# A change to a kernel

A Trainium2 kernel in raw Bass. Each change is traced through the code before it is run; then its result is given, and at the end why.

## The inputs

The reference program's inputs, by name, type and shape:

~~~text
L0_attn_x: float32 [8, 512, 256]
L0_attn_wq: float32 [64, 256]
L0_attn_wk: float32 [64, 256]
L0_attn_wv: float32 [64, 256]
L0_attn_wo: float32 [256, 64]
L0_ffn_gate_w: float32 [8, 256]
L0_ffn_wg: float32 [8, 256, 352]
L0_ffn_wu: float32 [8, 256, 352]
L0_ffn_wd: float32 [8, 352, 256]
L0_ffn_swg: float32 [256, 704]
L0_ffn_swu: float32 [256, 704]
L0_ffn_swd: float32 [704, 256]
L1_attn_Wq: float32 [256, 256]
L1_attn_bq: float32 [256]
L1_attn_Wk: float32 [256, 256]
L1_attn_bk: float32 [256]
L1_attn_Wv: float32 [256, 256]
L1_attn_bv: float32 [256]
L1_attn_Wp: float32 [256, 256]
L1_attn_bp: float32 [256]
L1_ffn_W1: float32 [8, 256, 1024]
L1_ffn_W2: float32 [8, 1024, 256]
L1_ffn_Wg: float32 [256, 8]
L1_ffn_bg: float32 [8]
~~~

## The kernel

This version passes the check below. Parts that the changes do not touch are left out, as marked.

~~~python
import itertools
from contextlib import ExitStack
import concourse.bass as bass
from concourse import mybir
F32 = mybir.dt.float32
F32R = mybir.dt.float32r
BF16 = mybir.dt.bfloat16
I32 = mybir.dt.int32
ALU = mybir.AluOpType
ACT = mybir.ActivationFunctionType
AX = mybir.AxisListType
P = 128
B, N, E = 8, 512, 256
TPB = N // P
NT = B * TPB
EC = E // P
D0 = 64
NX = 8
TOP = (2, 1)
INTER = 352
SI = 704
HID = 1024
NBLK = (NT * TOP[0] + NX - 1, NT * TOP[1] + NX - 1)
NBLK0, NBLK1 = NBLK
H, DH = 16, 16
G = 4
NG = H // G
ROWS_H = 3 * DH
ROWS_S, ROWS_T = 2 * ROWS_H, 2 * ROWS_H + 4
SLOTS = 4
EPS = 1e-5
# ... lines 32 to 37 stand in the diff
CH = 4
BEGIN, LEAD, LAST_STAGE = (0, 1, 2, 4, 6, 8, 10, 12), 10, 10
BM = B - 2
MIX_STEPS = LEAD + NC * BM + 2
# ... lines 42 to 55 left out
PLACES_AT = [range(at + 5, at + 7) if b + 1 == LIST_B[0] else range(at + 5, at + 8) for b, at in enumerate(GATE_AT)]
# ... lines 57 to 114 left out
def build(nc, a, out):
    ctx = ExitStack()
    with ctx:
        def sb(name, shape, dt=F32):
            return ctx.enter_context(nc.sbuf_tensor(name, shape, dt))
        def sem(name):
            return ctx.enter_context(nc.semaphore(name))
        X = sb("X", [P, NT, E])
        ARENA = 32768
        arena_at = nc.sbuf_base
        arena = sb("arena", [P, ARENA])
# ... lines 126 to 132 left out
        work = sb("work", [P, 8192])
        ident = sb("ident", [P, P])
        before = sb("before", [P, P])
# ... lines 136 to 155 left out
        blk_expert = sb("blk_expert", [P, 2, NBLK0], I32)
# ... lines 157 to 160 left out
        token_of = sb("token_of", [P, 2, NBLK0], I32)
        token_out = sb("token_out", [P, NBLK1], I32)
        small = sb("small", [P, 12, NT])
        normed = [nc.dram_tensor(f"normed{l}", [NT * P, E], F32, kind="Internal").ap() for l in range(2)]
        resid = nc.dram_tensor("resid", [NT * P, E], F32, kind="Internal").ap()
        results = nc.dram_tensor("results", [NBLK0 * P, E], F32, kind="Internal").ap()
        strips = nc.dram_tensor("strips", [2, 2, H // 2, 3, DH, N], F32, kind="Internal").ap()
        psum = ctx.enter_context(nc.psum_tensor("psum", [P, 8, 512], F32))
        def carve(t, at, *shape):
            n = 1
            for s in shape:
                n *= s
            v = t[:, at:at + n]
            names = "abcd"[:len(shape)]
            if len(shape) > 1:
# ... lines 176 to 182 stand in the diff
        sdn = carve(arena, 20224, NC, E)
        xnT_all = carve(arena, 21760, B, EC, N)
        w_kv = carve(arena, 29952, EC, 2 * D0)
        w_q = carve(arena, 30208, EC, D0)
        w_o = arena[0:D0, 30336:30336 + E]
        en_sb = carve(arena, 30592, 2, D0)
        qT_sb = carve(arena, 30720, 4, N)
        w_qkv = carve(arena, 30720, EC, 3 * E)
        w_p = carve(arena, 30720 + 1536, EC, E)
        first_got = carve(arena, 11840, 2 * TPB, E)
        v32 = carve(arena, 9792, 2, TPB, H, 2 * DH)
        pT_slots = [carve(arena, at, G, 3 * P) for at in (15616, 17152, 18688, 27904, 20224)]
        c_got = carve(arena, 8768, 4, E)
        w1_now = [carve(arena, at, EC, HID) for at in (23808, 27904)]
        w2_now = [carve(arena, at, HC, E) for at in (21760, 25856)]
        hT1 = carve(arena, 9792, 2, HID)
        xr1 = carve(arena, 8768, 4, E)
        xs1 = carve(arena, 13888, 3, E)
# ... lines 201 to 210 left out
        best, pick, rank, slot1 = (carve(arena, 15472 + TPB * i, TPB) for i in range(4))
        place_i = carve(arena, 15488, 2, TPB).bitcast(I32)
        block_row = carve(arena, 15496, NB1)
        found = [carve(arena, 15496 + NB1 * (1 + i), NB1) for i in range(2)]
        n_int, slot_int = n_tokens.bitcast(I32), slot1.bitcast(I32)
        ends = carve(work, 4512, NB1, NX)
        which = carve(work, 4512 + NB1 * NX, NB1)
        one_r = [carve(arena, 6144 + i * CH * P // 2, CH * P // 2).bitcast(BF16)
                 .rearrange("p (t r) -> p t r", t=CH) for i in range(NT // CH)]
        one_b = [carve(work, 4512 + NB1 * (NX + 1) + i * CH * 3 * NB1 // 2, CH * 3 * NB1 // 2).bitcast(BF16)
                 .rearrange("p (t k b) -> p t k b", t=CH, k=3) for i in range(NT // CH)]
        assert 4512 + NB1 * (NX + 1) + NT // CH * CH * 3 * NB1 // 2 <= 5632
        xn = carve(work, 0, 2, TPB, E)
        xnT = carve(work, 2048, 2, EC, N)
        kv_sb = carve(work, 4096, 2, TPB, 2 * D0)
        sil = carve(work, 5120, 2, N)
        ew_sb = carve(work, 6144, 2, E)
        aT_s = carve(work, 6656, 3, N)
# ... lines 229 to 236 stand in the diff
        oT2 = carve(work, 7168, EC, N)
        mx = small[:, 0:4, :].rearrange("p a b -> p (a b)").rearrange("p (s t h) -> p s t h", s=2, t=TPB)
        restart1 = small[:, 6:8, :].rearrange("p a b -> p (a b)")[:, 0:NX * (TPB + 1)]
        rec = small[:, 4, 0:TPB * G].rearrange("p (t g) -> p t g", t=TPB)
        x_in = a["x"].rearrange("b (t p) c -> p b t c", p=P)
        out_rows = out.rearrange("b n c -> (b n) c")
        heads = lambda v: v.rearrange("p (h d) -> p h d", d=DH)
        scale = (3.0 / D0) ** 0.5
# ... lines 245 to 252 stand in the diff
        xrow_got = [sem(f"xrow_got{i}") for i in range(4)]
        rows_got = [sem(f"rows_got{i}") for i in range(3)]
        result_kept = [sem(f"result_kept{i}") for i in range(3)]
        qk_placed = [sem(f"qk_placed{i}") for i in range(SLOTS)]
        strips_kept = [sem(f"strips_kept{i}") for i in range(2)]
        gathered = [sem(f"gathered{i}") for i in range(2 * TPB)]
        out_kept = [sem(f"out_kept{i}") for i in range(3)]
        bank_full = [sem(f"bank_full{i}") for i in range(8)]
        (stats_made, mv_made, veps_made, rstd_made, xn_made, xnT_act, xnT_dve, kv_made, q_made, en_made, ew_made,
         a_added, s_added, logits_made, sil_made, aTs_made, route_step, exp_made, hot_made, pieces_made) = (
            sem(n) for n in (
                "stats_made", "mv_made", "veps_made", "rstd_made", "xn_made", "xnT_act", "xnT_dve", "kv_made", "q_made",
# ... lines 265 to 272 stand in the diff
                "picked", "counted", "so_far_made", "placed", "pick_step", "scored", "experts_listed", "list_set", "one_hot_made",
                "rows_hot", "ones_made", "tokens_found", "tokens_listed"))
        (pads_zeroed, key_pads_made, pads_made, moe_added, bias_added, v_made, hi_made, lo_made, maxima_placed,
         mx_made, maxima_made, p_exped, p_masked, less_made, shift_made, oT_made, rec_made, o_made, oT2_act, oT2_dve, proj_added) = (
            sem(n) for n in (
# ... lines 278 to 280 left out
        aTs_read, pieces_read, count_made, masks_zeroed, token_step = (
            sem(n) for n in ("aTs_read", "pieces_read", "count_made", "masks_zeroed", "token_step"))
        block = ctx.enter_context(nc.Block())
        done, bank_of, in_bank = {}, {}, {}
        fills = [0] * 8
        def emptied(kind, *k):
            if kind == "turn":
                norm, b, c = k
                return (xnT_act, xnT_dve)[c], NORM[norm, b] + 1
            if kind == "gate":
# ... lines 291 to 300 left out
            if kind == "out":
                b, h = k
                return a_added, 2 * b + h + 1
            if kind == "up":
                b, c, u = k
                return (sil_made, aTs_made)[u], b * NC + c + 1
            if kind == "y":
                return s_added, k[0] + 1
            if kind == "counts":
                return route_step, SLOTS_AT
            if kind == "invert":
                return tokens_made, 1
            if kind == "ranks":
                return counted, k[0] + 1
            if kind == "list":
                return tokens_listed, k[0] + 1
            if kind == "rows":
# ... lines 318 to 327 stand in the diff
                u, i, hd = k
                return mx_made, (u * TPB + i) * G + hd + 1
            if kind == "again":
                return p_exped, exps_before(*k) + 1
            if kind == "maxima":
                return maxima_placed, G // 2 * (k[0] + 1)
            if kind == "values":
                return oT_made, k[0] + 1
            if kind == "o":
                return o_made, k[0] + 1
            if kind == "qk":
                return lo_made, qk_number(*k) + 1
            if kind == "v":
                b, t = k
                return v_made, TPB * b + t + 1
            if kind == "project":
                b, c = k
                return (oT2_act, oT2_dve)[c], b + 1
            if kind == "residual":
                b, half = k
                return proj_added, 2 * b + half + 1
            if kind == "up1":
                return h_made, k[0] + 1
            if kind == "down1":
                return y_made[1], k[0] + 1
            raise KeyError(kind)
        def fill(e, key, bk):
            if bk in in_bank:
                e.wait_ge(*emptied(*in_bank[bk]))
            fills[bk] += 1
            in_bank[bk], bank_of[key], done[key] = key, bk, (bank_full[bk], fills[bk])
        turns = {}
        def next_of(ring):
            n = turns.get(ring, 0)
            turns[ring] = n + 1
            return ring[n % len(ring)]
# ... lines 364 to 367 left out
        T_RING = (5, 4)
# ... lines 369 to 394 left out
        HOT_AT, SLOTS_AT, SLOT_AT, EXPERT_AT = 17, 33, 39, 42
# ... lines 396 to 404 left out
        def pe_turn_batch(e, norm, b, ring, halves=range(EC)):
            s = xn_slot(norm, b)
            e.wait_ge(xn_made, NORM[norm, b] + 1)
            for c in halves:
# ... lines 409 to 412 left out
                m.then_inc(bank_full[bk], 1)
        def pe_gate(e, l, b, src, norm, ring):
# ... lines 415 to 422 left out
            m.then_inc(bank_full[bk], 1)
        def pe_qkv0(e, b, ring):
# ... lines 425 to 428 left out
            if b == 0:
                e.wait_ge(wa_loaded, 16 * 5)
# ... lines 431 to 436 left out
            m.then_inc(bank_full[bk], 1)
# ... lines 438 to 441 left out
            m.then_inc(bank_full[bk], 1)
        def pe_energy(e, b, ring):
# ... lines 444 to 449 left out
            m.then_inc(bank_full[bk], 1)
        def pe_fold(e, b, ring):
# ... lines 452 to 454 left out
            e.matmul(psum[0:D0, bk, 0:E], en_sb[0:D0, b % 2, :], w_o, start=True, stop=True).then_inc(bank_full[bk], 1)
        def pe_out0(e, b, ring):
            e.wait_ge(ew_made, b + 1)
            e.wait_ge(q_made, b + 1)
            for h in range(TPB // 2):
# ... lines 460 to 465 left out
                m.then_inc(bank_full[bk], 1)
        def pe_shared_up(e, b, c, ring, halves=range(2)):
            w = SC[c]
            pair = next_of(ring)
            if c == 0 and halves[0] == 0:
                e.wait_ge(xnT_act, NORM[1, b] + 1)
                e.wait_ge(xnT_dve, NORM[1, b] + 1)
                if b == 0:
                    e.wait_ge(sh_loaded, 16 * 6)
            if c == NC - 1:
# ... lines 476 to 481 left out
                m.then_inc(bank_full[bk], 1)
                return
            for u in halves:
# ... lines 485 to 489 left out
                m.then_inc(bank_full[bk], 1)
        def pe_shared_down(e, b, c, banks):
# ... lines 492 to 496 left out
            for t in range(TPB):
                m = e.matmul(psum[:, banks[t // 2], (t % 2) * E:(t % 2 + 1) * E], aT_s[0:w, q, t * P:(t + 1) * P], sdn[0:w, c, :],
                             start=(c == 0 and t % 2 == 0), stop=(c == NC - 1 and t % 2 == 1), skip_group_check=True)
                if c == NC - 1 and t % 2 == 1:
                    m.then_inc(bank_full[banks[t // 2]], 1)
                elif c < NC - 1 and t == TPB - 1:
                    m.then_inc(aTs_read, 1)
        def pe_counts(e, ring):
            bk = next_of(ring)
            fill(e, ("counts",), bk)
            e.wait_ge(route_step, HOT_AT)
            flat = route_tiles["eq"].rearrange("p t x -> p (t x)")
            e.matmul(psum[:, bk, 0:256], before[:, :], flat, start=True, stop=True)
            e.matmul(psum[:, bk, 256:512], ones[:, :], flat, start=True, stop=True).then_inc(bank_full[bk], 1)
        def pe_piece(e, n, ring):
# ... lines 512 to 521 left out
            if n == last:
                m.then_inc(bank_full[bk], 1)
# ... lines 524 to 557 left out
        def pe_turn_rows(e, l, b, xs, bk):
            fill(e, ("rows", l, b), bk)
            e.wait_ge(rows_got[b % 3], 16 * (b // 3 + 1 + (ROWS_BEFORE[b % 3] if l else 0)))
            for c in range(EC):
                m = e.transpose(psum[:, bk, c * P:(c + 1) * P], xs[:, b % 3, c * P:(c + 1) * P], ident[:, :])
            m.then_inc(bank_full[bk], 1)
        ROWS_BEFORE = [len(range(i, NBLK0, 3)) for i in range(3)]
# ... lines 565 to 573 stand in the diff
                if b >= 0:
                    bk = next_of(o_ring)
                    fill(e, ("down0", b), bk)
# ... lines 577 to 610 stand in the diff
            w = hi_key - lo_key
            if i == 0 and half == 0:
                e.wait_ge(qk_placed[slot], 16 * PLACED * (u // SLOTS + 1))
            for k in range(2):
                hd = 2 * half + k
                if k == 0 or w > 2 * P:
                    bk = next_of(s_ring(u))
                    fill(e, ("scores", u, i, hd), bk)
                    at = 0
                else:
                    at = w
                    bank_of["scores", u, i, hd] = bk
                    done["scores", u, i, hd] = done["scores", u, i, hd - 1]
                    in_bank[bk] = ("scores", u, i, hd)
                m = e.matmul(psum[:, bk, at:at + w], qT[0:ROWS_S, slot, half, i * P:(i + 1) * P],
                             kz[slot][0:ROWS_S, hd, lo_key:hi_key], start=True, stop=True)
                if k == 1 or w > 2 * P:
                    m.then_inc(bank_full[bk], 1)
        def pe_again(e, u, j, half):
# ... lines 630 to 634 left out
            for k in range(2):
# ... lines 636 to 646 left out
                if k == 1 or w > 2 * P:
                    m.then_inc(bank_full[bk], 1)
        def pe_maxima(e, u, ring):
# ... lines 650 to 655 left out
            m.then_inc(bank_full[bk], 1)
        def pe_values(e, u, ring):
# ... lines 658 to 667 left out
            m.then_inc(bank_full[bk], 1)
        def pe_out_rows(e, u, ring):
# ... lines 670 to 674 left out
            m.then_inc(bank_full[bk], 1)
        def pe_qk(e, b, c, i, k, ring):
            xs = NORM[2, b] % 2
            if k == 0:
                if c == 0 and i == 0:
                    e.wait_ge(xnT_act, NORM[2, b] + 1)
                    e.wait_ge(xnT_dve, NORM[2, b] + 1)
                    if b == 0:
                        e.wait_ge(wc_loaded, 16 * 2)
# ... lines 684 to 687 left out
            if k == EC - 1:
                m.then_inc(bank_full[bk], 1)
        def pe_v(e, b, t, ring):
# ... lines 691 to 696 left out
            m.then_inc(bank_full[bk], 1)
        def pe_project(e, b, c, ring):
# ... lines 699 to 703 left out
            m.then_inc(bank_full[bk], 1)
        def pe_residual(e, b, half, t, ring):
# ... lines 706 to 714 left out
            if t == 1:
                m.then_inc(bank_full[bk], 1)
        def pe_ranks(e, b, ring):
# ... lines 718 to 723 left out
            if b + 1 in LIST_B:
                m = e.matmul(psum[:, bk, n:n + NX], ones[:, :], sums[:, :, TPB], start=False, stop=True,
                             skip_group_check=True)
            m.then_inc(bank_full[bk], 1)
        def pe_list(e, i, ring):
# ... lines 729 to 736 left out
            m.then_inc(bank_full[bk], 1)
        def pe_up1(e, k, u):
            e.wait_ge(xsT_made[1], k + 1)
# ... lines 740 to 747 left out
            m.then_inc(bank_full[bk], 1)
        def pe_down1(e, k, ring):
            bk = next_of(ring)
            fill(e, ("down1", k), bk)
            e.wait_ge(h_made, k + 1)
# ... lines 753 to 756 left out
            m.then_inc(bank_full[bk], 1)
# ... lines 758 to 822 left out
        def act_turned(e, norm, b, dst):
            e.wait_ge(*done["turn", norm, b, 0])
            e.activation(dst, psum[:, bank_of["turn", norm, b, 0], :], ACT.Copy).then_inc(xnT_act, 1)
# ... lines 826 to 834 left out
        def act_mix(e):
            e.dma_start(w_kv, a["wkvT"].rearrange("(c p) n -> p c n", p=P)).then_inc(wa_loaded, 16)
            e.dma_start(w_q, a["wqT"].rearrange("(c p) n -> p c n", p=P)).then_inc(wa_loaded, 16)
            e.dma_start(w_o, a["woT"]).then_inc(wa_loaded, 16)
            for l, n in enumerate(("gate0T", "gate1")):
                e.dma_start(w_gate[:, l, :, :], a[n].rearrange("(c p) n -> p c n", p=P)).then_inc(wa_loaded, 16)
            for dst, n, w in ((b_v, "bv", E), (b_p, "bp", E), (b_gate, "bg", NX)):
                e.dma_start(dst[:, :], a[n].rearrange("(o n) -> o n", o=1).broadcast_to([P, w])).then_inc(bias_loaded, 16)
            e.dma_start(b_qk[:, :, :].rearrange("p i c -> p (i c)"), a["bqkT"]).then_inc(bias_loaded, 16)
            for s in range(MIX_STEPS):
# ... lines 845 to 858 left out
                for b in due(s, 3):
# ... lines 860 to 862 left out
                    e.activation(kv_sb[:, b % 2, :, :], psum[:, bank_of["kv", b], :], ACT.Copy).then_inc(kv_made, 1)
# ... lines 864 to 868 left out
                if s == ROUTED_AT:
                    e.wait_ge(route_step, 2)
                    e.activation(route_tiles["sc"], route_tiles["lg"], ACT.Exp).then_inc(exp_made, 1)
        def act_silu(e, b, c):
# ... lines 873 to 875 left out
            e.wait_ge(*done["up", b, c, 0])
            at = SC[c] if c == NC - 1 else 0
            e.activation(sil[0:SC[c], n % 2, :], psum[at:at + SC[c], bank_of["up", b, c, 0], :],
# ... lines 879 to 885 stand in the diff
            for s in range(NBLK0 + 5):
# ... lines 887 to 899 stand in the diff
                e.wait_ge(result_kept[i], 16 * len(range(i, NBLK0, 3)))
            for s in range(FIRST_STEP, LAST_STEP):
                for k in blocks_at(s, ROWS_AT, 1):
# ... lines 903 to 911 left out
                for u, _ in unit(s, VALUES_AT + 1, 1):
# ... lines 913 to 915 left out
                    e.activation(oT, psum[:, bank_of["values", u], :], ACT.Copy).then_inc(oT_made, 1)
# ... lines 917 to 920 left out
                for b, _ in batch(s, 28):
# ... lines 922 to 924 left out
                    e.activation(oT2[:, 0, :], psum[:, bank_of["project", b, 0], :], ACT.Copy).then_inc(oT2_act, 1)
# ... lines 926 to 970 left out
        def act_high(e, b, c, i):
            if EC * b + c > 0:
                e.wait_ge(strips_kept[i], 16 * KEPT * (EC * b + c))
            if qk_number(b, c, i) == 0:
                e.wait_ge(bias_loaded, 16 * 4)
# ... lines 976 to 978 left out
        def act_hidden1(e, k):
            if k >= 2:
                e.wait_ge(*done["down1", k - 2])
            e.wait_ge(*done["up1", k, 1])
            e.activation(hT1[:, k % 2, :], psum[:, UP_BANK[k % 2]:UP_BANK[k % 2] + 2, :].rearrange("p a n -> p (a n)"),
                         ACT.Gelu_apprx_tanh).then_inc(h_made, 1)
# ... lines 985 to 994 left out
        def dve_scale(e, norm, b):
# ... lines 996 to 1003 left out
            if norm >= 2:
                e.tensor_scalar(less[:, s], mv[:, s, 0], -1.0, None, ALU.mult).then_inc(less_made, 1)
# ... lines 1006 to 1019 left out
        def dve_turned(e, norm, b, dst):
            e.wait_ge(*done["turn", norm, b, 1])
            e.tensor_copy(dst, psum[:, bank_of["turn", norm, b, 1], :]).then_inc(xnT_dve, 1)
# ... lines 1023 to 1027 left out
        def dve_consts(e):
# ... lines 1029 to 1036 left out
            e.tensor_scalar(descending[:, :], blk_no[:, 0:NX], -1.0, float(NX), ALU.mult, ALU.add).then_inc(consts_made, 1)
        def dve_mix(e):
            dve_consts(e)
            finder = dve_find(e)
            for s in range(MIX_STEPS):
# ... lines 1042 to 1062 left out
                for b in due(s, 3):
# ... lines 1064 to 1066 left out
                    e.tensor_copy(qT_sb[0:D0, b % 4, :], psum[0:D0, bank_of["q0", b], :]).then_inc(q_made, 1)
# ... lines 1068 to 1085 left out
        def dve_hidden(e, b, c):
# ... lines 1087 to 1095 left out
            e.tensor_tensor(aT_s[0:w, n % 3, :], sil[0:w, n % 2, :], psum[0:w, bank_of["up", b, c, 1], :],
                            ALU.mult).then_inc(aTs_made, 1)
# ... lines 1098 to 1106 left out
        def dve_route(e):
# ... lines 1108 to 1112 left out
            def then(instruction):
                n_route[0] += 1
                instruction.then_inc(route_step, 1)
                e.wait_ge(route_step, n_route[0])
# ... lines 1117 to 1213 left out
        def dve_invert(e):
# ... lines 1215 to 1217 left out
            for j in range(TOP[0]):
                ints = [part[:, i, :].bitcast(I32) for i in range(2)]
                e.wait_ge(route_step, SLOT_AT)
                e.tensor_scalar(ints[0], slot_of[:, j, :], P - 1, None, ALU.bitwise_and)
                e.tensor_scalar(ints[1], slot_of[:, j, :], P.bit_length() - 1, None,
                                ALU.arith_shift_right).then_inc(part_made, 1)
                e.wait_ge(part_made, 2 * j + 1)
                e.tensor_copy(part[:, 2:4, :], part[:, 0:2, :].bitcast(I32)).then_inc(part_made, 1)
                e.wait_ge(part_made, 2 * j + 2)
                for q in range(NT // CH):
# ... lines 1228 to 1239 left out
                    e.tensor_scalar(hot_b[s][:, :, 1, :], hot_b[s][:, :, 2, :], row_no[:, 0:1], None,
                                    ALU.mult).then_inc(pieces_made, 1)
# ... lines 1242 to 1250 left out
            e.scalar_tensor_tensor(f[1], tile_no, float(P), f[0], ALU.mult, ALU.add).then_inc(token_step, 1)
            e.wait_ge(token_step, 2)
            e.tensor_copy(token_of[:, 0, 0:NBLK0], f[1]).then_inc(tokens_made, 1)
# ... lines 1254 to 1271 left out
        def dve_pick(e, b):
            wide = lambda v: v.rearrange("p (t o) -> p t o", o=1).broadcast_to([P, TPB, NX])
            each = lambda v: v.rearrange("p (o x) -> p o x", o=1).broadcast_to([P, TPB, NX])
            if b == 0:
                e.wait_ge(bias_loaded, 16 * 4)
# ... lines 1277 to 1289 left out
            e.tensor_tensor_scan(sums.rearrange("p x t -> p (x t)"), restart1, chosen.rearrange("p x t -> p (x t)"), 0.0, ALU.mult, ALU.add).then_inc(picked, 1)
# ... lines 1291 to 1331 left out
        def dve_list_piece(e, i, n):
# ... lines 1333 to 1352 left out
            e.tensor_scalar(row, one, row_no[:, 0:1], None, ALU.mult).then_inc(ones_made, 1)
        def dve_tokens(e, i):
# ... lines 1355 to 1360 left out
            e.scalar_tensor_tensor(f[1], tile_no, float(P), f[0], ALU.mult, ALU.add).then_inc(tokens_found, 1)
            e.wait_ge(tokens_found, 4 * i + 2)
            e.tensor_copy(token_of[:, 1, first:first + n], f[1])
            e.scalar_tensor_tensor(f[0], one, -float(PAD), f[1], ALU.mult, ALU.add).then_inc(tokens_found, 1)
# ... lines 1365 to 1368 left out
        def dve_result(e, k):
            if k >= 3:
                e.wait_ge(out_kept[k % 3], 16 * (k // 3))
            e.wait_ge(xrow_got[k % 4], 16 * (k // 4 + 1))
            e.wait_ge(*done["down1", k])
            e.tensor_tensor(y1[:, k % 3, :], psum[:, bank_of["down1", k], 0:E], xr1[:, k % 4, :],
# ... lines 1375 to 1400 stand in the diff
            routing = [(at, dve_pick(e, b)) for b, at in enumerate(PICK_AT)]
            routing += [(at, dve_places(e, b)) for b, at in enumerate(PLACES_AT)]
            routing += [(at, dve_list(e, i)) for i, at in enumerate(LIST_AT)]
            for s in range(FIRST_STEP, LAST_STEP):
# ... lines 1405 to 1414 left out
                for b, _ in batch(s, 29):
# ... lines 1416 to 1418 left out
                    e.tensor_copy(oT2[:, 1, :], psum[:, bank_of["project", b, 1], :]).then_inc(oT2_dve, 1)
# ... lines 1420 to 1469 left out
        def dve_add_fetched(e, t, j):
            src, got, n = got_slot(t, j)
# ... lines 1472 to 1475 left out
            e.wait_ge(got, n)
            e.scalar_tensor_tensor(X[:, t, :], src, top_w[:, j, t:t + 1], X[:, t, :], ALU.mult,
                                   ALU.add).then_inc(moe_added, 1)
        def dve_v(e, b, t):
            if t == 0:
# ... lines 1481 to 1483 left out
                if b == 0:
                    e.wait_ge(bias_loaded, 16 * 4)
# ... lines 1486 to 1503 left out
        def dve_maxima(e, u):
# ... lines 1505 to 1510 left out
            e.tensor_scalar(high, m_in, -1.0, None, ALU.mult).then_inc(maxima_made, 1)
            e.wait_ge(maxima_made, 2 * u + 1)
            e.scalar_tensor_tensor(low, m_in, -1.0, high.bitcast(F32), ALU.mult, ALU.subtract).then_inc(maxima_made, 1)
        def dve_out_rows(e, u):
# ... lines 1515 to 1523 left out
            e.tensor_tensor(o[:, :, G * DH * g:G * DH * (g + 1)].rearrange("p t (h d) -> p t h d", h=G), v[:, :, :, 0:DH],
                            rec.rearrange("p t (h i) -> p t h i", i=1).broadcast_to([P, TPB, G, DH]),
                            ALU.mult).then_inc(o_made, 1)
        def dve_residual(e, b, half):
            t0 = b * TPB + 2 * half
            e.wait_ge(bias_added, b + 1)
            e.wait_ge(*done["residual", b, half])
            e.tensor_tensor(X[:, t0:t0 + 2, :].rearrange("p t c -> p (t c)"), X[:, t0:t0 + 2, :].rearrange("p t c -> p (t c)"),
                            psum[:, bank_of["residual", b, half], :], ALU.add).then_inc(proj_added, 1)
# ... lines 1533 to 1537 left out
        def pool_consts(e):
            e.memset(minus_half[:, :], -0.5)
            e.memset(ident[:, :], 0.0).then_inc(ident_made, 1)
# ... lines 1541 to 1555 left out
        def pool_scale(e, norm, b):
# ... lines 1557 to 1559 left out
            if norm >= 2:
                e.wait_ge(less_made, norm_number(norm, b) + 1)
                e.wait_ge(rstd_made, NORM[norm, b] + 1)
                e.tensor_tensor(shift[:, s], less[:, s], rstd[:, s], ALU.mult).then_inc(shift_made, 1)
# ... lines 1564 to 1569 left out
        def pool_experts0(e):
            e.wait_ge(tokens_made, 1)
# ... lines 1572 to 1580 left out
        def pool_fetch(e, t, j):
            dst, got, _ = got_slot(t, j)
            if t == 0 and j == 0:
                for i in range(3):
                    e.wait_ge(result_kept[i], 16 * len(range(i, NBLK0, 3)))
                e.wait_ge(*done["down0", NBLK0 - 1])
# ... lines 1587 to 1589 left out
            e.indirect_dma_start(out=dst, out_offset=None, in_=results,
                                 in_offset=bass.IndirectOffsetOnAxis(ap=slot_of[:, j, t:t + 1], axis=0)
                                 ).then_inc(got, 16)
# ... lines 1593 to 1610 left out
        def pool_attention(e):
            for s in range(FIRST_STEP, LAST_STEP):
                for b, _ in batch(s, -12):
                    t0 = b * TPB
                    e.wait_ge(xn_made, NORM[2, b] + 1)
                    if b == 0:
                        e.wait_ge(bias_loaded, 16 * 4)
# ... lines 1618 to 1620 left out
                for u, j in unit(s, AGAIN_AT, 4):
# ... lines 1622 to 1626 left out
                    if j < TPB - 1:
                        m = e.affine_select(out=pT(u, j)[:, :, w - P:w], in_=pT(u, j)[:, :, w - P:w], compare_op=ALU.is_ge,
                                            fill=0.0, base=0, pattern=[[0, G], [-1, P]], channel_multiplier=1)
# ... lines 1630 to 1684 left out
        def sp_place(e, u):
            slot, m, h0 = u % SLOTS, u // 2, G * (u % 2)
# ... lines 1687 to 1699 left out
        def sp_first_weights(e, k):
# ... lines 1701 to 1706 left out
            if k >= 2:
                e.wait_ge(*done["up1", k - 2, 1])
            x = e.value_load(blk_expert[0:1, 1, k:k + 1], min_val=0, max_val=NX - 1)
            e.dma_start(w1_now[k % 2].rearrange("p c n -> p (c n)"),
                        a["w1"][bass.ds(x, 1), :, :].rearrange("x p n -> p (x n)")).then_inc(w1_got[k % 2], 16)
        def sp_second_weights(e, k):
            if k < 2:
                e.wait_ge(*done["again", (NU - 4, NU - 2)[k], TPB - 1, G - 1])
            else:
                e.wait_ge(*done["down1", k - 2])
# ... lines 1717 to 1722 stand in the diff
            for i, n in enumerate(("swg", "swu")):
                w, at = SC[NC - 1], (NC - 1) * P
                cols = a[n].rearrange("(c p) n -> p c n", p=P)
                e.dma_start(sgu[:, :, i, :], cols[:, :, 0:at]).then_inc(sh_loaded, 16)
# ... lines 1727 to 1736 stand in the diff
            for b in range(B):
                keep_normed(e, 0, b)
            for b in range(B - 4, B):
                e.wait_ge(*done["out", b, 1])
            e.dma_start(w_qkv, a["wqkvT"].rearrange("(c p) n -> p c n", p=P)).then_inc(wc_loaded, 16)
            e.dma_start(w_p, a["wpT"].rearrange("(c p) n -> p c n", p=P)).then_inc(wc_loaded, 16)
# ... lines 1743 to 1749 stand in the diff
                for first in (-5, -4):
                    for u, _ in unit(s, first, 1):
                        if u % 2 == (first == -5):
                            sp_place(e, u)
# ... lines 1754 to 1768 left out
def kernel(**inputs):
    import numpy as np
    import concourse.bacc as bacc
    from concourse.bass_utils import run_bass_kernel_spmd
    g = {k: np.asarray(v) for k, v in inputs.items()}
    arrays = {
        "x": g["L0_attn_x"],
        "wkvT": np.concatenate([g["L0_attn_wk"], g["L0_attn_wv"]]).T,
# ... lines 1777 to 1783 stand in the diff
        "wpT": g["L1_attn_Wp"].T, "bp": g["L1_attn_bp"],
        "w1": g["L1_ffn_W1"].reshape(NX, EC, P, HID).transpose(0, 2, 1, 3).reshape(NX, P, EC * HID),
        "w2": g["L1_ffn_W2"].reshape(NX, HC, P, E).transpose(0, 2, 1, 3).reshape(NX, P, HC * E), "gate1": g["L1_ffn_Wg"], "bg": g["L1_ffn_bg"],
    }
    arrays = {f"in_{k}": np.ascontiguousarray(v) for k, v in arrays.items()}
    nc = bacc.Bacc("TRN2", target_bir_lowering=False, num_devices=1)
    aps = {k[3:]: nc.dram_tensor(k, v.shape, mybir.dt.from_np(v.dtype), kind="ExternalInput").ap()
           for k, v in arrays.items()}
    out = nc.dram_tensor("out", arrays["in_x"].shape, F32, kind="ExternalOutput").ap()
    build(nc, aps, out)
    return run_bass_kernel_spmd(nc, [arrays], core_ids=[0]).results[0]["out"]
~~~

## The check

Each version is built for the chip and then run in the instruction-level simulator with its race detector on. The run must end, and the outputs must be finite and agree with the reference within bounds. A version can fail by a data race, a semaphore race, a deadlock, NaN or inf, wrong values, a read of memory that it has not written, or a refusal by the build. The simulator fills memory that was never written with NaN and refuses most reads of bytes that still belong to an earlier tile.

## Change 1, to the kernel above

~~~diff
--- before.py
+++ after.py
@@ -32,6 +32,7 @@
 MASKED = -3.0e38
 DC = 3
 IC = [P, P, INTER - 2 * P]
+TAILS = (D0, INTER - 2 * P - D0)
 SC = [P] * 5 + [SI - 5 * P]
 NC = len(SC)
 HC = HID // P
@@ -176,7 +177,7 @@
                 v = v.rearrange(f"p ({' '.join(names)}) -> p {' '.join(names)}",
                                 **{k: s for k, s in zip(names, shape)})
             return v
-        wu0 = carve(arena, 0, NX, EC, 2 * INTER)
+        wu0 = carve(arena, 0, 4, EC, 2 * INTER)
         wd0 = carve(arena, 11264, NX, DC, E)
         sgu = carve(arena, 17408, EC, 2, (NC - 1) * P)
         sgu_last = carve(arena, 17408 + EC * 2 * (NC - 1) * P, EC, 2 * SC[NC - 1])
@@ -229,8 +230,10 @@
         xs0 = carve(work, 4096, 3, E)
         xsT0 = carve(work, 3072, 2, E)
         y0 = carve(work, 5376, 3, E)
-        hsil = carve(work, 6144, 2, INTER)
-        aT0 = carve(work, 6848, 2, DC * P)
+        sil_thin = carve(work, 4864, P)
+        sil_wide = carve(work, 4992, 2, P)
+        sil0 = carve(work, 6144, 2, 2 * P)
+        aT0 = carve(work, 6656, 4, DC * P)
         masked = carve(work, 4096, 2 * 3 * P // 2).bitcast(BF16).rearrange("p (s n) -> p s n", s=2)
         oT = carve(work, 5632, N)
         o = carve(work, 6144, TPB, E)
@@ -245,8 +248,9 @@
         ident_made, iota_made, rows_made, consts_made = (
             sem(n) for n in ("ident_made", "iota_made", "rows_made", "consts_made"))
         x_loaded = [sem(f"x_loaded{b}") for b in range(B)]
-        wa_loaded, bias_loaded, wu0_loaded, wd0_loaded, sh_loaded, wc_loaded = (
-            sem(n) for n in ("wa_loaded", "bias_loaded", "wu0_loaded", "wd0_loaded", "sh_loaded", "wc_loaded"))
+        wa_loaded, bias_loaded, wd0_loaded, sh_loaded, wc_loaded = (
+            sem(n) for n in ("wa_loaded", "bias_loaded", "wd0_loaded", "sh_loaded", "wc_loaded"))
+        wu0_got = [sem(f"wu0_got{i}") for i in range(4)]
         w1_got, w2_got = ([sem(f"{n}_got{i}") for i in range(2)] for n in ("w1", "w2"))
         normed_kept = [sem(f"normed_kept{i}") for i in range(2)]
         tokens_kept = [sem(f"tokens_kept{b}") for b in range(B)]
@@ -265,8 +269,8 @@
                 "en_made", "ew_made", "a_added", "s_added", "logits_made", "sil_made", "aTs_made", "route_step",
                 "exp_made", "hot_made", "pieces_made"))
         xsT_made, y_made = ([sem(f"{n}_l{l}") for l in range(2)] for n in ("xsT_made", "y_made"))
-        sil0_made, hsil_made, aT0_made, h_made, tokens_made, part_made = (
-            sem(n) for n in ("sil0_made", "hsil_made", "aT0_made", "h_made", "tokens_made", "part_made"))
+        sil0_made, main_made, rest_sil, aT0_made, h_made, tokens_made, part_made = (
+            sem(n) for n in ("sil0_made", "main_made", "rest_sil", "aT0_made", "h_made", "tokens_made", "part_made"))
         (picked, counted, so_far_made, placed, pick_step, scored, experts_listed, list_set, one_hot_made,
          rows_hot, ones_made, tokens_found, tokens_listed) = (
             sem(n) for n in (
@@ -318,10 +322,9 @@
                 l, b = k
                 return xsT_made[l], b + 1
             if kind == "up0":
-                b, u = k
-                return (sil0_made, hsil_made)[u], b + 1
-            if kind == "h0":
-                return aT0_made, k[0] + 1
+                return main_made, k[0] + 1
+            if kind == "rest0":
+                return aT0_made, min(2 * k[0] + 2, NBLK0)
             if kind == "down0":
                 return y_made[0], k[0] + 1
             if kind == "scores":
@@ -565,9 +568,16 @@
         def pe_experts0(e):
             o_ring = (6, 7)
             e.wait_ge(route_step, EXPERT_AT)
-            e.wait_ge(wu0_loaded, 16 * 4)
             e.wait_ge(wd0_loaded, 16 * 3)
             for s in range(NBLK0 + 5):
+                b = s - 3
+                if 0 <= b < NBLK0:
+                    pe_up0(e, b)
+                    if ends_pair(b):
+                        pe_rest0(e, pair_of(b))
+                b = s - 2
+                if 0 < b < NBLK0:
+                    pe_turn_rows(e, 0, b, xs0, next_of(T_RING))
                 b = s - 5
                 if b == NBLK0 - 1:
                     pe_shared_up(e, BM, 0, FIRST_RING, range(1))
@@ -577,34 +587,36 @@
                     e.wait_ge(aT0_made, b + 1)
                     x = e.value_load(blk_expert[0:1, 0, b:b + 1], min_val=0, max_val=NX - 1)
                     for c in range(DC):
-                        m = e.matmul(psum[:, bk, 0:E], aT0[0:IC[c], b % 2, c * P:(c + 1) * P],
+                        m = e.matmul(psum[:, bk, 0:E], aT0[0:IC[c], b % 4, c * P:(c + 1) * P],
                                      wd0[0:IC[c], bass.ds(x, 1), c, :], start=(c == 0), stop=(c == DC - 1))
                     m.then_inc(bank_full[bk], 1)
-                b = s - 4
-                if 0 <= b < NBLK0:
-                    bk = next_of(T_RING)
-                    fill(e, ("h0", b), bk)
-                    e.wait_ge(hsil_made, b + 1)
-                    for c in range(DC):
-                        m = e.transpose(psum[0:IC[c], bk, c * P:(c + 1) * P], hsil[:, b % 2, c * P:c * P + IC[c]],
-                                        ident[:, :])
-                    m.then_inc(bank_full[bk], 1)
-                b = s - 3
-                if 0 <= b < NBLK0:
-                    pair = ((2, 3), (0, 1))[b % 2]
-                    e.wait_ge(xsT_made[0], b + 1)
-                    for u in range(2):
-                        fill(e, ("up0", b, u), pair[u])
-                    x = e.value_load(blk_expert[0:1, 0, b:b + 1], min_val=0, max_val=NX - 1)
-                    for u in range(2):
-                        for c in range(EC):
-                            m = e.matmul(psum[:, pair[u], 0:INTER], xsT0[:, b % 2, c * P:(c + 1) * P],
-                                         wu0[:, bass.ds(x, 1), c, u * INTER:(u + 1) * INTER],
-                                         start=(c == 0), stop=(c == EC - 1))
-                        m.then_inc(bank_full[pair[u]], 1)
-                b = s - 2
-                if 0 < b < NBLK0:
-                    pe_turn_rows(e, 0, b, xs0, next_of(T_RING))
+        def pair_of(b):
+            return range(b - b % 2, b + 1)
+        def ends_pair(b):
+            return b % 2 == 1 or b == NBLK0 - 1
+        def pe_up0(e, b):
+            e.wait_ge(xsT_made[0], b + 1)
+            e.wait_ge(wu0_got[b % 4], 16 * (b // 4 + 1))
+            fill(e, ("up0", b), b % 2)
+            for q in range(4):
+                for c in range(EC):
+                    m = e.matmul(psum[:, b % 2, q * P:(q + 1) * P], wu0[:, b % 4, c, q * P:(q + 1) * P],
+                                 xsT0[:, b % 2, c * P:(c + 1) * P], start=(c == 0), stop=(c == EC - 1))
+            m.then_inc(bank_full[b % 2], 1)
+        def pe_rest0(e, pair):
+            q, bk = pair[0] // 2, 2 + pair[0] // 2 % 2
+            fill(e, ("rest0", q), bk)
+            for b in pair:
+                for c in range(EC):
+                    m = e.matmul(psum[:, bk, b % 2 * P:(b % 2 + 1) * P], wu0[:, b % 4, c, 4 * P:5 * P],
+                                 xsT0[:, b % 2, c * P:(c + 1) * P], start=(c == 0), stop=(c == EC - 1))
+            for c in range(EC):
+                for b in pair:
+                    half = b % 2 * D0
+                    m = e.matmul(psum[half:half + 2 * TAILS[1], bk, 2 * P:3 * P], wu0[:, b % 4, c, 5 * P:2 * INTER],
+                                 xsT0[:, b % 2, c * P:(c + 1) * P], start=(c == 0), stop=(c == EC - 1),
+                                 skip_group_check=True)
+            m.then_inc(bank_full[bk], 1)
         def pe_scores(e, u, i, half):
             slot = u % SLOTS
             lo_key, hi_key = window(i)
@@ -879,7 +891,7 @@
                          ACT.Silu).then_inc(sil_made, 1)
         def act_turned_rows(e, l, b, xsT):
             if b >= 2:
-                e.wait_ge(*done["up0" if l == 0 else "up1", b - 2, 1])
+                e.wait_ge(*done["rest0", (b - 2) // 2] if l == 0 else done["up1", b - 2, 1])
             e.wait_ge(*done["rows", l, b])
             e.activation(xsT[:, b % 2, :], psum[:, bank_of["rows", l, b], 0:E], ACT.Copy).then_inc(xsT_made[l], 1)
         def act_experts0(e):
@@ -887,13 +899,26 @@
                 b = s - 3
                 if 0 <= b < NBLK0:
                     if b >= 2:
-                        e.wait_ge(*done["h0", b - 2])
-                    e.wait_ge(*done["up0", b, 0])
-                    e.activation(hsil[:, b % 2, :], psum[:, bank_of["up0", b, 0], 0:INTER],
+                        e.wait_ge(main_made, b - 1)
+                    e.wait_ge(*done["up0", b])
+                    e.activation(sil0[:, b % 2, :], psum[:, bank_of["up0", b], 0:2 * P],
                                  ACT.Silu).then_inc(sil0_made, 1)
+                    if ends_pair(b):
+                        act_rest0(e, pair_of(b))
                 b = s - 2
                 if 0 <= b < NBLK0:
                     act_turned_rows(e, 0, b, xsT0)
+        def act_rest0(e, pair):
+            q, n, w = pair[0] // 2, len(pair), TAILS[1]
+            if q >= 1:
+                e.wait_ge(aT0_made, 2 * q)
+            e.wait_ge(*done["rest0", q])
+            bk = bank_of["rest0", q]
+            e.activation(sil_wide[0:D0, 0:n, :], psum[D0:2 * D0, bk, 0:n * P].rearrange("p (b n) -> p b n", b=n), ACT.Silu)
+            for b in pair:
+                half = b % 2 * D0
+                m = e.activation(sil_thin[half:half + w, :], psum[half + w:half + 2 * w, bk, 2 * P:3 * P], ACT.Silu)
+            m.then_inc(rest_sil, 1)
         def act_attention(e):
             e.wait_ge(*done["down0", NBLK0 - 1])
             for i in range(3):
@@ -1375,26 +1400,31 @@
                             ALU.add).then_inc(y_made[1], 1)
         def dve_experts0(e):
             for s in range(NBLK0 + 5):
+                b = s - 3
+                if 0 <= b < NBLK0:
+                    if b >= 4:
+                        e.wait_ge(*done["down0", b - 4])
+                    e.wait_ge(sil0_made, b + 1)
+                    e.tensor_tensor(aT0[:, b % 4, 0:2 * P], sil0[:, b % 2, :],
+                                    psum[:, bank_of["up0", b], 2 * P:4 * P], ALU.mult).then_inc(main_made, 1)
+                    if ends_pair(b):
+                        dve_rest0(e, pair_of(b))
                 b = s - 5
                 if b >= 0:
                     if b >= 3:
                         e.wait_ge(result_kept[b % 3], 16 * (b // 3))
                     e.wait_ge(*done["down0", b])
                     e.tensor_copy(y0[:, b % 3, :], psum[:, bank_of["down0", b], 0:E]).then_inc(y_made[0], 1)
-                b = s - 4
-                if 0 <= b < NBLK0:
-                    bk = bank_of["h0", b]
-                    if b >= 2:
-                        e.wait_ge(*done["down0", b - 2])
-                    e.wait_ge(*done["h0", b])
-                    e.tensor_copy(aT0[:, b % 2, 0:2 * P], psum[:, bk, 0:2 * P])
-                    e.tensor_copy(aT0[0:IC[2], b % 2, 2 * P:3 * P], psum[0:IC[2], bk, 2 * P:3 * P]).then_inc(aT0_made, 1)
-                b = s - 3
-                if 0 <= b < NBLK0:
-                    e.wait_ge(sil0_made, b + 1)
-                    e.wait_ge(*done["up0", b, 1])
-                    e.tensor_tensor(hsil[:, b % 2, :], hsil[:, b % 2, :], psum[:, bank_of["up0", b, 1], 0:INTER],
-                                    ALU.mult).then_inc(hsil_made, 1)
+        def dve_rest0(e, pair):
+            q, n, w = pair[0] // 2, len(pair), TAILS[1]
+            bk, s0 = bank_of["rest0", q], pair[0] % 4
+            e.wait_ge(rest_sil, q + 1)
+            e.tensor_tensor(aT0[0:D0, s0:s0 + n, 2 * P:3 * P], sil_wide[0:D0, 0:n, :],
+                            psum[0:D0, bk, 0:n * P].rearrange("p (b n) -> p b n", b=n), ALU.mult)
+            for b in pair:
+                half = b % 2 * D0
+                e.tensor_tensor(aT0[D0:D0 + w, b % 4, 2 * P:3 * P], sil_thin[half:half + w, :],
+                                psum[half:half + w, bk, 2 * P:3 * P], ALU.mult).then_inc(aT0_made, 1)
         def dve_attention(e):
             e.wait_ge(*done["down0", NBLK0 - 1])
             dve_no_tokens(e)
@@ -1717,6 +1747,12 @@
             x = e.value_load(blk_expert[0:1, 1, k:k + 1], min_val=0, max_val=NX - 1)
             e.dma_start(w2_now[k % 2].rearrange("p c n -> p (c n)"),
                         a["w2"][bass.ds(x, 1), :, :].rearrange("x p n -> p (x n)")).then_inc(w2_got[k % 2], 16)
+        def sp_up0_weights(e, b):
+            if b >= 4:
+                e.wait_ge(*done["rest0", (b - 4) // 2])
+            x = e.value_load(blk_expert[0:1, 0, b:b + 1], min_val=0, max_val=NX - 1)
+            e.dma_start(wu0[:, b % 4, :, :].rearrange("p c n -> p (c n)"),
+                        a["wgu"][bass.ds(x, 1), :, :].rearrange("x p n -> p (x n)")).then_inc(wu0_got[b % 4], 16)
         def sp_mix(e):
             for b in range(B):
                 e.dma_start(X[:, b * TPB:(b + 1) * TPB, :], x_in[:, b, :, :]).then_inc(x_loaded[b], 16)
@@ -1727,10 +1763,6 @@
                 e.dma_start(sgu_last[:, :, (1 - i) * w:(2 - i) * w], cols[:, :, at:SI]).then_inc(sh_loaded, 16)
             e.dma_start(sdn[:, 0:5, :], a["swd"][0:5 * P, :].rearrange("(c p) n -> p c n", p=P)).then_inc(sh_loaded, 16)
             e.dma_start(sdn[0:SC[5], 5, :], a["swd"][5 * P:SI, :]).then_inc(sh_loaded, 16)
-            for i, n in enumerate(("wg", "wu")):
-                for c in range(EC):
-                    e.dma_start(wu0[:, :, c, i * INTER:(i + 1) * INTER],
-                                a[n][:, c * P:(c + 1) * P, :].rearrange("x p n -> p x n")).then_inc(wu0_loaded, 16)
             for c in range(DC):
                 e.dma_start(wd0[0:IC[c], :, c, :],
                             a["wd"][:, c * P:c * P + IC[c], :].rearrange("x p n -> p x n")).then_inc(wd0_loaded, 16)
@@ -1743,7 +1775,12 @@
         @block.sync
         def _(e):
             sp_mix(e)
+            e.wait_ge(route_step, EXPERT_AT)
+            for b in range(4):
+                sp_up0_weights(e, b)
             for b in range(NBLK0):
+                if 4 <= b + 3 < NBLK0:
+                    sp_up0_weights(e, b + 3)
                 e.wait_ge(y_made[0], b + 1)
                 e.dma_start(results[b * P:(b + 1) * P, :], y0[:, b % 3, :]).then_inc(result_kept[b % 3], 16)
             for s in range(FIRST_STEP, LAST_STEP):
@@ -1777,7 +1814,11 @@
         "wqT": g["L0_attn_wq"].T,
         "woT": g["L0_attn_wo"].T,
         "gate0T": g["L0_ffn_gate_w"].T,
-        "wg": g["L0_ffn_wg"], "wu": g["L0_ffn_wu"], "wd": g["L0_ffn_wd"],
+        "wgu": np.concatenate([g[n][:, :, i:j] for i, j, names in (
+            (0, 2 * P, ("L0_ffn_wg", "L0_ffn_wu")), (2 * P, 2 * P + D0, ("L0_ffn_wu", "L0_ffn_wg")),
+            (2 * P + D0, INTER, ("L0_ffn_wu", "L0_ffn_wg"))) for n in names], axis=2)
+               .reshape(NX, EC, P, 2 * INTER).transpose(0, 2, 1, 3).reshape(NX, P, EC * 2 * INTER),
+        "wd": g["L0_ffn_wd"],
         "swg": g["L0_ffn_swg"], "swu": g["L0_ffn_swu"], "swd": g["L0_ffn_swd"],
         "wqkvT": np.concatenate([g["L1_attn_Wq"], g["L1_attn_Wk"], g["L1_attn_Wv"]]).T,
         "bqkT": np.concatenate([g["L1_attn_bk"], g["L1_attn_bq"]]).reshape(-1, P).T, "bv": g["L1_attn_bv"],
~~~

### Trace

1. Hunks in order.
   - TAILS = (64, 32).
   - wu0 shrinks from 8 experts to 4 slots (arena 0 to 5632).
   - work gets sil_thin, sil_wide, sil0 and a four-slot aT0; hsil goes.
   - Semaphores: wu0_got[4], main_made and rest_sil come in; wu0_loaded and hsil_made go.
   - emptied(): "up0" is re-keyed, "rest0" replaces "h0".
   - PE: hidden units now land on partitions, so the h0 transposes go. up0 uses banks 0/1, rest0 banks 2/3, down0 reads aT0 slot b % 4.
   - ACT: sil0 plus act_rest0. DVE: main product plus dve_rest0.
   - SP: expert weights streamed per block. Host: array wgu replaces wg and wu.

2. Work bytes, in columns. xs0 is 4096–4864, sil_thin 4864–4992, sil_wide 4992–5248, y0 5376–6144, sil0 6144–6656, aT0 6656 + 4*384 = 8192, exactly the end of work. None overlap; xsT0 is 3072–3584.
   Does aT0's new part hit aT_s (6656–8192) from the shared expert? DVE writes aT0 only after sil0_made, which follows PE's up0, which PE issues after its mix work; PE matmuls complete in program order. The old readers are finished.
   sil_wide overlaps kv_sb and sil (5120 up). ACT itself writes sil in the mix. The write to sil_wide follows `e.wait_ge(*done["rest0", q])`, behind PE's route_step wait. The exact DVE order in the mix is left out; the gathers also need tokens_made from DVE.

3. Host layout against slices. Columns of wgu: wg 0:256, wu 0:256 (to 512), wu 256:320, wg 256:320 (to 640), wu 320:352, wg 320:352 (to 704). Reshape and transpose give [NX, P, 2*704], matching carve(4, EC, 704).
   up0: q = 0, 1 give gate and q = 2, 3 give up, in columns 0:256 and 256:512. ACT reads 0:2*P, DVE reads 2*P:4*P: silu(gate)*up.
   rest0 columns 512:640: partitions 0:64 up, 64:128 gate. ACT reads D0:2*D0, DVE reads 0:D0.
   Tail: half..half+32 up, half+32..half+64 gate, as read.
   aT0 chunk 2 then holds units 256–319 on partitions 0–63 and 320–351 on 64–95, the 96 rows wd0 takes with IC[2] = 96. Values agree.

4. Accumulation. In up0 the four q groups each finish both c before the next starts, so clearing the bank's bits harms no unfinished group; 512 fp32 columns fill one bank.
   In rest0 the tail groups interleave over b: c=0 b0, c=0 b1, c=1 b0, c=1 b1. Could the second start clear the first group's bits? The Trainium skill's PSUM page says the clear covers the bank in only the 32-partition quadrants written. Outputs are partitions 0–63 and 64–127, so quadrants 0, 1 and 2, 3. No clash; the wide groups are already complete and only their bits are lost.
   Output start 64 with 64 columns is a legal column tile.

5. Operands. ACT moves partitions 64–127 to 0–63, 32–63 to 0–31 and 96–127 to 64–95, all on quadrant starts. DVE has one SBUF and one PSUM input at the same start partition; for half = 0 the output starts at 64. One PSUM input only, so no rule is broken. The [64, n, 128] views match for n = 2 and n = 1.

6. Block count: NBLK0 = 32*2 + 7 = 71, so pairs 0..34 are full and q = 35 is block 70 alone. emptied("rest0", 35) gives min(72, 71) = 71, matching one aT0_made per block. ends_pair(70) is true; s0 = 70 % 4 = 2. Full pairs start at slot 0 or 2, so s0+2 never passes 4.

7. Buffer reuse.
   - sil0: ACT waits main_made >= b-1, so block b-2 was consumed.
   - sil_wide, sil_thin: ACT waits aT0_made >= 2q, reached only when DVE has finished pair q-1; the wide product precedes it on DVE's FIFO.
   - rest_sil is raised by the pair's last activation; earlier ones precede it on ACT.
   - aT0: DVE waits down0 of b-4 before the main write; at the pair's end, b-5 was already covered.
   - xsT0: is slot b-1 overwritten while rest0 of pair (b-1, b) still reads it? Writing block b+1 waits done["rest0", (b-1)//2], that very pair. Closed.
   - Banks 0/1: the next fill waits main_made, which follows sil0_made, so ACT's read is covered as well as DVE's. Banks 2/3 wait both aT0_made counts.

8. Weight slots. PE waits wu0_got[b % 4] >= 16*(b//4+1). SP reloads after rest0 of the pair holding b-4, which follows that block's up0 on PE. One load per semaphore is in flight at a time, because the next waits on a PE event behind the previous wait. The four first loads overwrite arena bytes that the old code also filled with wu0. The value_load follows route_step >= EXPERT_AT, the condition PE used before reading blk_expert.

9. Could SP deadlock? Loop b=0 waits y_made 1: down0(0) sits at PE s=5, after up0(2); weights 2 are loaded.
   b=1 loads block 4 after rest0[0] (s=4), then needs down0(1) at s=6, after up0(3).
   b=2 loads 5; y_made 3 needs s=7, behind up0(4): loaded at b=1.
   b=3 loads 6 after rest0[1] (s=6); y_made 4 needs s=8, behind up0(5) and rest0[2].
   In general down0(b) is behind up0(b+2), loaded at loop b-1, and load b+3 needs rest0 ending at most at block b (s=b+3). The last load is block 70 at b=67.

10. ACT, DVE and PE within a step. PE: up0(s-3), rest0, turn rows(s-2), down0(s-5). ACT: up0(s-3), rest, then xsT(s-2), whose rest0 wait is for at latest this step's rest0, already issued by PE. DVE: main(s-3) needs down0(s-7), PE step s-2; then rest, then y0 of s-5.
    PE's fill for up0(s-3) needs main(s-5), DVE step s-2. down0(s-5) waits aT0_made >= s-4: for even b that pair ended at step b+4, for odd b also before b+5. No cycle.

11. Removed waits: h0 guarded hsil and aT0, both replaced in step 7. At s=75 pe_shared_up fills a FIRST_RING bank, whose numbers are left out; every possible occupant has an emptied entry already reachable. Attention starts on down0(70), behind all new reads. Semaphores grow by 4 and the total is not printed in full. Other uses of the removed names would lie in unseen lines.

12. No fault was found. The riskiest accesses are the xsT0 rewrite and the wu0 slot reload under the late pair matmuls; `e.wait_ge(*done["rest0", (b - 2) // 2] ...)` and `e.wait_ge(*done["rest0", (b - 4) // 2])` close them. The forecast is a pass, with residual doubt over left-out lines.

Verdict before the run: it passes the check (chance of passing: 84 in 100).

### Result

The version passed the check. It also gave the right result on a Trainium2 chip.

## Why change 1 passed

A near version failed with a data race:

~~~text
PsumBankConflict: PSUM bank conflict (core 0): PE WRITE(psum) and the earlier DVE READ(psum) both use PSUM bank 2, partitions 0-31, and nothing orders them: the earlier instruction is DVE instruction #427 and engine PE is only synchronized with DVE instructions through #425.
Prior Instruction I-13955 : DVE TensorTensor wait:S[wide_sil]>=1 out=[dt.float32@work_set+7168:[[8192, 64], [1, 128]]] in=[dt.float32@work_set+6400:[[8192, 64], [1, 128]], dt.float32@psum_set+1024:[[4096, 64], [1, 128]]] op=AluOpType.mult  update:S[wide_made]++1
[cut]
~~~

From that version to this one (the hunks that bear on the fault; 5 others are left out):

~~~diff
--- before.py
+++ after.py
@@ -323,6 +324,6 @@
             if kind == "up0":
                 return main_made, k[0] + 1
-            if kind == "thin0":
-                return aT0_made, k[0] + 1
+            if kind == "rest0":
+                return aT0_made, min(2 * k[0] + 2, NBLK0)
             if kind == "down0":
                 return y_made[0], k[0] + 1
@@ -357,7 +358,4 @@
             if bk in in_bank:
                 e.wait_ge(*emptied(*in_bank[bk]))
-            fills[bk] += 1
-            in_bank[bk], bank_of[key], done[key] = key, bk, (bank_full[bk], fills[bk])
-        def fill_beside(key, bk):
             fills[bk] += 1
             in_bank[bk], bank_of[key], done[key] = key, bk, (bank_full[bk], fills[bk])
@@ -577,6 +575,5 @@
                     pe_up0(e, b)
                     if ends_pair(b):
-                        for b2 in pair_of(b):
-                            pe_thin0(e, b2)
+                        pe_rest0(e, pair_of(b))
                 b = s - 2
                 if 0 < b < NBLK0:
@@ -599,28 +596,26 @@
             return b % 2 == 1 or b == NBLK0 - 1
         def pe_up0(e, b):
-            main, beside = b % 2, 2 + b // 2 % 2
             e.wait_ge(xsT_made[0], b + 1)
             e.wait_ge(wu0_got[b % 4], 16 * (b // 4 + 1))
-            fill(e, ("up0", b), main)
+            fill(e, ("up0", b), b % 2)
             for q in range(4):
                 for c in range(EC):
-                    m = e.matmul(psum[:, main, q * P:(q + 1) * P], wu0[:, b % 4, c, q * P:(q + 1) * P],
+                    m = e.matmul(psum[:, b % 2, q * P:(q + 1) * P], wu0[:, b % 4, c, q * P:(q + 1) * P],
                                  xsT0[:, b % 2, c * P:(c + 1) * P], start=(c == 0), stop=(c == EC - 1))
-            m.then_inc(bank_full[main], 1)
-            if b % 2 == 0:
-                fill(e, ("wide0", b), beside)
-            else:
-                fill_beside(("wide0", b), beside)
+            m.then_inc(bank_full[b % 2], 1)
+        def pe_rest0(e, pair):
+            q, bk = pair[0] // 2, 2 + pair[0] // 2 % 2
+            fill(e, ("rest0", q), bk)
+            for b in pair:
+                for c in range(EC):
+                    m = e.matmul(psum[:, bk, b % 2 * P:(b % 2 + 1) * P], wu0[:, b % 4, c, 4 * P:5 * P],
+                                 xsT0[:, b % 2, c * P:(c + 1) * P], start=(c == 0), stop=(c == EC - 1))
             for c in range(EC):
-                m = e.matmul(psum[:, beside, b % 2 * P:(b % 2 + 1) * P], wu0[:, b % 4, c, 4 * P:5 * P],
-                             xsT0[:, b % 2, c * P:(c + 1) * P], start=(c == 0), stop=(c == EC - 1))
-            m.then_inc(bank_full[beside], 1)
-        def pe_thin0(e, b):
-            beside, half = 2 + b // 2 % 2, b % 2 * D0
-            fill_beside(("thin0", b), beside)
-            for c in range(EC):
-                m = e.matmul(psum[half:half + 2 * TAILS[1], beside, 2 * P:3 * P], wu0[:, b % 4, c, 5 * P:2 * INTER],
-                             xsT0[:, b % 2, c * P:(c + 1) * P], start=(c == 0), stop=(c == EC - 1))
-            m.then_inc(bank_full[beside], 1)
+                for b in pair:
+                    half = b % 2 * D0
+                    m = e.matmul(psum[half:half + 2 * TAILS[1], bk, 2 * P:3 * P], wu0[:, b % 4, c, 5 * P:2 * INTER],
+                                 xsT0[:, b % 2, c * P:(c + 1) * P], start=(c == 0), stop=(c == EC - 1),
+                                 skip_group_check=True)
+            m.then_inc(bank_full[bk], 1)
         def pe_scores(e, u, i, half):
             slot = u % SLOTS
@@ -907,27 +902,22 @@
                         e.wait_ge(main_made, b - 1)
                     e.wait_ge(*done["up0", b])
-                    e.activation(sil0[:, b % 2, 0:2 * P], psum[:, bank_of["up0", b], 0:2 * P],
+                    e.activation(sil0[:, b % 2, :], psum[:, bank_of["up0", b], 0:2 * P],
                                  ACT.Silu).then_inc(sil0_made, 1)
-                    if b >= 2:
-                        e.wait_ge(wide_made, b - 1)
-                    e.wait_ge(*done["wide0", b])
-                    e.activation(sil0[0:D0, b % 2, 2 * P:3 * P],
-                                 psum[D0:2 * D0, bank_of["wide0", b], b % 2 * P:(b % 2 + 1) * P],
-                                 ACT.Silu).then_inc(wide_sil, 1)
                     if ends_pair(b):
-                        for b2 in pair_of(b):
-                            act_thin0(e, b2)
+                        act_rest0(e, pair_of(b))
                 b = s - 2
                 if 0 <= b < NBLK0:
                     act_turned_rows(e, 0, b, xsT0)
-        def act_thin0(e, b):
-            if b >= 2:
-                e.wait_ge(aT0_made, b - 1)
-            e.wait_ge(*done["thin0", b])
-            w, got = TAILS[1], psum[:, bank_of["thin0", b], 2 * P:3 * P]
-            if b % 2 == 0:
-                e.activation(sil_even[0:w, :], got[w:2 * w, :], ACT.Silu).then_inc(thin_sil, 1)
-            else:
-                e.activation(sil0[D0:D0 + w, b % 2, 2 * P:3 * P], got[D0 + w:D0 + 2 * w, :], ACT.Silu).then_inc(thin_sil, 1)
+        def act_rest0(e, pair):
+            q, n, w = pair[0] // 2, len(pair), TAILS[1]
+            if q >= 1:
+                e.wait_ge(aT0_made, 2 * q)
+            e.wait_ge(*done["rest0", q])
+            bk = bank_of["rest0", q]
+            e.activation(sil_wide[0:D0, 0:n, :], psum[D0:2 * D0, bk, 0:n * P].rearrange("p (b n) -> p b n", b=n), ACT.Silu)
+            for b in pair:
+                half = b % 2 * D0
+                m = e.activation(sil_thin[half:half + w, :], psum[half + w:half + 2 * w, bk, 2 * P:3 * P], ACT.Silu)
+            m.then_inc(rest_sil, 1)
         def act_attention(e):
             e.wait_ge(*done["down0", NBLK0 - 1])
@@ -1413,16 +1403,11 @@
                 b = s - 3
                 if 0 <= b < NBLK0:
-                    if b >= 3:
-                        e.wait_ge(*done["down0", b - 3])
+                    if b >= 4:
+                        e.wait_ge(*done["down0", b - 4])
                     e.wait_ge(sil0_made, b + 1)
-                    e.tensor_tensor(aT0[:, b % 3, 0:2 * P], sil0[:, b % 2, 0:2 * P],
+                    e.tensor_tensor(aT0[:, b % 4, 0:2 * P], sil0[:, b % 2, :],
                                     psum[:, bank_of["up0", b], 2 * P:4 * P], ALU.mult).then_inc(main_made, 1)
-                    e.wait_ge(wide_sil, b + 1)
-                    e.tensor_tensor(aT0[0:D0, b % 3, 2 * P:3 * P], sil0[0:D0, b % 2, 2 * P:3 * P],
-                                    psum[0:D0, bank_of["wide0", b], b % 2 * P:(b % 2 + 1) * P],
-                                    ALU.mult).then_inc(wide_made, 1)
                     if ends_pair(b):
-                        for b2 in pair_of(b):
-                            dve_thin0(e, b2)
+                        dve_rest0(e, pair_of(b))
                 b = s - 5
                 if b >= 0:
@@ -1431,12 +1416,14 @@
                     e.wait_ge(*done["down0", b])
                     e.tensor_copy(y0[:, b % 3, :], psum[:, bank_of["down0", b], 0:E]).then_inc(y_made[0], 1)
-        def dve_thin0(e, b):
-            e.wait_ge(thin_sil, b + 1)
-            w, got = TAILS[1], psum[:, bank_of["thin0", b], 2 * P:3 * P]
-            if b % 2 == 0:
-                e.tensor_tensor(aT0[D0:D0 + w, b % 3, 2 * P:3 * P], sil_even[0:w, :], got[0:w, :], ALU.mult).then_inc(aT0_made, 1)
-            else:
-                e.tensor_tensor(aT0[D0:D0 + w, b % 3, 2 * P:3 * P], sil0[D0:D0 + w, b % 2, 2 * P:3 * P],
-                                got[D0:D0 + w, :], ALU.mult).then_inc(aT0_made, 1)
+        def dve_rest0(e, pair):
+            q, n, w = pair[0] // 2, len(pair), TAILS[1]
+            bk, s0 = bank_of["rest0", q], pair[0] % 4
+            e.wait_ge(rest_sil, q + 1)
+            e.tensor_tensor(aT0[0:D0, s0:s0 + n, 2 * P:3 * P], sil_wide[0:D0, 0:n, :],
+                            psum[0:D0, bk, 0:n * P].rearrange("p (b n) -> p b n", b=n), ALU.mult)
+            for b in pair:
+                half = b % 2 * D0
+                e.tensor_tensor(aT0[D0:D0 + w, b % 4, 2 * P:3 * P], sil_thin[half:half + w, :],
+                                psum[half:half + w, bk, 2 * P:3 * P], ALU.mult).then_inc(aT0_made, 1)
         def dve_attention(e):
             e.wait_ge(*done["down0", NBLK0 - 1])
~~~

The exposed place is bank 2 or 3, which now holds both blocks of a pair at once. The PSUM page's rule is that two engines must not access one bank × quadrant together, even at disjoint columns.

In this version `fill(e, ("rest0", q), bk)` waits for the bank's previous pair through `aT0_made`. PE then writes all wide and thin products, and only the last matmul raises `bank_full[bk]`. ACT waits `done["rest0", q]`. DVE reads after `rest_sil`, which follows ACT's last read. So no PE write to that bank remains while a reader is in it.

The near version released the even block early. `wide0` raised `bank_full[beside]`, ACT and DVE consumed it, and PE issued the rest of the pair through `fill_beside`, which has no wait. The message shows DVE #427 waiting `S[wide_sil]>=1` and reading from psum+1024, bank 2, columns 0 to 127: block 0's wide product. PE was ordered only through #425. The PE instruction is not printed; likely it is block 1's `wide0` matmul in columns 128 to 255. Disjoint columns did not help.

Interleaved tail starts hold by the same page: the two halves write quadrants 0–1 and 2–3, so neither clears the other's bits.

The trace in hindsight. Step 7 closed the reuse from pair to pair: banks 2/3 are refilled only after `aT0_made`, and `sil_wide` and `sil_thin` are guarded by the same semaphore. Step 4 closed the interleaved tail groups correctly. The trace never tested a PE write for one block of the pair against a read of the other block, the near version's fault; step 2 only quoted the ACT wait that closes it. Steps 2 and 11 rested on left-out lines: the DVE order in the mix, the FIRST_RING banks, the full semaphore total and other uses of removed names. The pass settles those doubts for this build and simulator run, and the right result on the chip agrees.

To carry over. When two blocks' matmul outputs are packed into one PSUM bank, check that no reader is released until the last write of the pair in any shared bank × quadrant, or that PE waits for that reader before its next write there; disjoint columns give no protection.
